# A change to a kernel

A Trainium2 kernel in raw Bass. Each change is traced through the code before it is run; then its result is given, and at the end why.

## The inputs

From the reference program:

~~~python
kernel_name = 'mk_macaron_d2_jaxref_r8_8c9dd1'
~~~

The reference program's inputs, by name, type and shape:

~~~text
L0_attn_x: float32 [4, 512, 128]
L0_attn_W_qkv: float32 [128, 3072]
L0_attn_RF: float32 [16, 64, 64]
L0_attn_W_out: float32 [1024, 128]
L0_attn_b_out: float32 [128]
L0_ffn_w_gate: float32 [16, 128]
L0_ffn_w1_e: float32 [16, 64, 128]
L0_ffn_w3_e: float32 [16, 64, 128]
L0_ffn_w2_e: float32 [16, 128, 64]
L0_ffn_w1_s: float32 [128, 128]
L0_ffn_w3_s: float32 [128, 128]
L0_ffn_w2_s: float32 [128, 128]
L1_attn_w_qkv: float32 [128, 3072]
L1_attn_w_o: float32 [1024, 128]
L1_attn_log_p: float32 [16, 1, 1]
L1_attn_log_a: float32 [16, 1, 1]
L1_attn_w1: float32 [32, 32]
L1_attn_b1: float32 [32]
L1_attn_w2: float32 [32, 16]
L1_attn_b2: float32 [16]
L1_ffn_Wg: float32 [128, 512]
L1_ffn_bg: float32 [512]
L1_ffn_Wu: float32 [128, 512]
L1_ffn_bu: float32 [512]
L1_ffn_Wd: float32 [512, 128]
L1_ffn_bd: float32 [128]
L1_ffn_Wq: float32 [128, 512]
L1_ffn_keys: float32 [4, 64, 2, 64]
L1_ffn_down_embed: float32 [512, 128]
L1_ffn_up_embed: float32 [512, 128]
~~~

## The kernel

This version passes the check below. Parts that the changes do not touch are left out, as marked.

~~~python
from contextlib import ExitStack
from concourse import bass, mybir
F32 = mybir.dt.float32
F16 = mybir.dt.float16
BF16 = mybir.dt.bfloat16
ALU = mybir.AluOpType
ACT = mybir.ActivationFunctionType
AX_X = mybir.AxisListType.X
class Lane:
    def __init__(self, sem):
        self.sem = sem
        self.items = []
        self.n = 0
    def add(self, fn, after=(), mark=True):
        self.items.append((fn, tuple(after), mark))
        if mark:
            self.n += 1
        return (self.sem, self.n)
    def issue(self, eng):
        seen = {}
        for fn, after, mark in self.items:
            for sem, value in after:
                if seen.get(sem.name, 0) < value:
                    eng.wait_ge(sem, value)
                    seen[sem.name] = value
            ins = fn(eng)
            if mark:
                ins.then_inc(self.sem, 1)
class Slot:
    def __init__(self, ap):
        self.ap = ap
        self.free = []
    def take(self):
        waits, self.free = self.free, []
        return waits
class Ring:
    def __init__(self, slots):
        self.slots = slots
        self.i = 0
    def next(self):
        s = self.slots[self.i % len(self.slots)]
        self.i += 1
        return s
def build(nc, t, out):
    with ExitStack() as ctx:
        def sb(name, shape, dt=F32):
            return ctx.enter_context(nc.sbuf_tensor(name, shape, dt))
        def sem(name):
            return ctx.enter_context(nc.semaphore(name))
        pe, act, dve, pool, sp = (Lane(sem(n)) for n in ("s_pe", "s_act", "s_dve", "s_pool", "s_sp"))
        PS = [Slot(ctx.enter_context(nc.psum_tensor(f"ps{i}", [128, 512], F32))) for i in range(8)]
# ... lines 52 to 54 left out
        idf = sb("idf", [128, 128])
        idb = sb("idb", [128, 128], BF16)
        ones = sb("ones", [128, 128])
        tri = sb("tri", [128, 4, 4])
        small = sb("small", [128, 1024])
        park = sb("park", [128, 4096])
        def half(a, n):
            return park[:, a:a + n // 2].bitcast(F16)
        wgu_h, wgu_l = half(0, 1024), half(512, 1024)
        wk_h, wk_l = half(1024, 512), half(1280, 512)
        de_h, de_l = half(1536, 512), half(1792, 512)
        wdue = park[:, 2048:3072].rearrange("p (b n) -> p b n", b=8)
        parked = nc.dram_tensor("parked", (128, 3072), F32, kind="Internal").ap()
        bgu = sb("bgu", [128, 8])
        rows = sb("rows", [1, 256])
        wa_h, wa_l = sb("wa_h", [128, 5120], F16), sb("wa_l", [128, 5120], F16)
        wo_h, wo_l = sb("wo_h", [128, 1024], F16), sb("wo_l", [128, 1024], F16)
        cs = sb("cs", [128, 2, 512])
        ws_h, ws_l = sb("ws_h", [128, 128], F16), sb("ws_l", [128, 128], F16)
        idh = sb("idh", [128, 128], F16)
        w2b = sb("w2b", [128, 64])
        b1c = sb("b1c", [128, 1])
        b2r = sb("b2r", [128, 1])
        ct_h, ct_l = sb("ct_h", [128, 640], F16), sb("ct_l", [128, 640], F16)
        pa = sb("pa", [128, 4])
        pab = sb("pab", [128, 2, 16])
        b2b = sb("b2b", [128, 16])
        reg0 = sb("reg0", [128, 8192])
        o = 0
        def r0(n, dt=F32):
            nonlocal o
            w = n if dt == F32 else n // 2
            v = reg0[:, o:o + w]
            o += w
            return v if dt == F32 else v.bitcast(dt)
        w13_h, w13_l = r0(2304, F16), r0(2304, F16)
        w2 = r0(1152).rearrange("p (b n) -> p b n", b=9)
        wg_h, wg_l = r0(16, F16), r0(16, F16)
        wq_h, wq_l = r0(1024, F16), r0(1024, F16)
        wkr_h, wkr_l = r0(1024, F16), r0(1024, F16)
        wv_h, wv_l = r0(1024, F16), r0(1024, F16)
        wout = r0(1024).rearrange("p (b n) -> p b n", b=8)
        sel = r0(1024, BF16)[0:48, :].rearrange("p (b n) -> p b n", b=8)
        assert o <= 8192
        kn = reg0[:, :].rearrange("p (h v) -> p h v", h=16)
        NW = 24608
        work = sb("work", [128, NW])
        def wk(a, n, dt=F32):
            assert a + n <= NW
            v = work[:, a:a + n]
            return v if dt == F32 else v.bitcast(dt)
        ctb = wk(23000, 1024, BF16)[0:48, :]
        def mm(o_, l, r, start, stop, after=(), mark=False):
            return pe.add(lambda e: e.matmul(o_, l, r, start=start, stop=stop), after, mark)
        def tp(o_, i_, ident, after=(), mark=False):
            return pe.add(lambda e: e.transpose(o_, i_, ident), after, mark)
        def af(o_, i_, f, after=(), **kw):
            return act.add(lambda e: e.activation(o_, i_, f, **kw), after)
        def tt(lane, o_, a, b, op, after=()):
            return lane.add(lambda e: e.tensor_tensor(o_, a, b, op), after)
        def ts(lane, o_, a, s1, s2, op0, op1=None, after=()):
            if op1 is None:
                return lane.add(lambda e: e.tensor_scalar(o_, a, s1, None, op0), after)
            return lane.add(lambda e: e.tensor_scalar(o_, a, s1, s2, op0, op1), after)
        def stt(o_, a, s, b, op0, op1, after=(), **kw):
            return dve.add(lambda e: e.scalar_tensor_tensor(out=o_, in0=a, scalar=s, in1=b, op0=op0, op1=op1, **kw),
                           after)
        def cp(lane, o_, i_, after=()):
            return lane.add(lambda e: e.tensor_copy(o_, i_), after)
        def red(o_, i_, op, after=()):
            return dve.add(lambda e: e.tensor_reduce(o_, i_, AX_X, op), after)
        def ms(lane, o_, v, after=()):
            return lane.add(lambda e: e.memset(o_, v), after)
        loads = {}
        def load(key, dst, src, after=(), lane=sp):
            if key not in loads:
                loads[key] = [sem(f"l_{key}"), 0]
            s = loads[key]
            s[1] += 16
            sm = s[0]
            lane.add(lambda e: e.dma_start(dst, src).then_inc(sm, 16), after, False)
        def got(key):
            return (loads[key][0], loads[key][1])
        xin = t["x"].rearrange("b (q p) d -> p (b q) d", p=128)
# ... lines 139 to 141 left out
        st = 14000
# ... lines 143 to 149 left out
        s_qk = wk(st + 2320, 2048).rearrange("p (b n) -> p b n", b=16)
        s_wv = wk(st + 4368, 1024)
        s_rf = wk(st + 5392, 1024).rearrange("p (b n) -> p b n", b=8)
        load("a0", s_qk, t["wqkT"])
        load("a0", s_rf, t["rf"])
        load("a0", s_wv, t["wv0"])
        load("a0", wout, t["wout"])
        s_gu = wk(st + 6416, 1024)
        s_wqT = wk(st + 7440, 512).rearrange("p (b n) -> p b n", b=4)
        s_key = wk(st + 7952, 512).rearrange("p (b n) -> p b n", b=4)
        s_de = wk(st + 8464, 512)
        load("f1", s_gu, t["wgu"])
        load("f1", s_wqT, t["wqT"])
# ... lines 163 to 166 left out
        load("f1", rows[:, :], t["rows"])
        load("a1", cs[:, :, :], t["c_rope"])
        load("a1", w2b[:, :], t["w2b"])
        load("a1", b1c[:, :], t["b1c"])
        load("a1", b2r[64:128, :], t["b2r"])
        load("a1", pa[:, 0:1], t["lp_c"])
        load("a1", pa[:, 1:2], t["la_c"])
        load("a1", pab[:, :, :], t["pab"])
        load("a1", b2b[:, :], t["b2b"])
        k_ones = ms(dve, ones[:, :], 1.0)
        k_idb = cp(dve, idb[:, :], idf[:, :], [got("id")])
        k_idh = cp(dve, idh[:, :], idf[:, :], [got("id")])
        k_idf = got("id")
        k_sel = cp(dve, sel.rearrange("p b n -> p (b n)"), wk(23000, 1024)[0:48, :], [got("cst")])
        def split(hi, lo, src, after, lane):
            a = af(hi, src, ACT.Copy, after)
            return tt(lane, lo, src, hi, ALU.subtract, [a, *after])
        k_gate = split(wg_h, wg_l, s_gate, [got("w13")], dve)
        k_w13 = split(w13_h, w13_l, s_w13, [got("w13")], dve)
        k_wv = split(wv_h, wv_l, s_wv, [got("a0")], pool)
        k_gu = split(wgu_h, wgu_l, s_gu, [got("f1")], pool)
        k_de = split(de_h, de_l, s_de, [got("f1")], pool)
        def fold(dst_h, dst_l, lefts, rights, n, after, ring):
            done = []
            for q in range(n):
# ... lines 192 to 196 left out
                h, l = dst_h[:, 512 * q:512 * q + 512], dst_l[:, 512 * q:512 * q + 512]
                a = af(h, bk.ap[:, :], ACT.Copy, [m])
                d = tt(dve, l, bk.ap[:, :], h, ALU.subtract, [a, m])
                bk.free = [d]
                done.append(d)
            return done[-1]
        mv = small[:, 0:32].rearrange("p (t s) -> p t s", s=2)
        rs = small[:, 32:96].rearrange("p (k t) -> p k t", t=16)
        bst = small[:, 96:192].rearrange("p (t s) -> p t s", s=6)
        XH = [Slot(park[:, 3072 + 512 * i:3584 + 512 * i].rearrange("p (t d) -> p t d", t=4)) for i in range(2)]
        xh_ring = Ring(XH)
        xt_free = []
        EPS = 1e-5
        def layernorm(x_ready, banks):
            nonlocal xt_free
            xt_wait, xt_free = xt_free, []
            done = []
            ring = Ring(banks)
            for c in range(4):
                r = slice(4 * c, 4 * c + 4)
                for i in range(4 * c, 4 * c + 4):
                    b = dve.add(lambda e, i=i: e.bn_stats(bst[:, i, :], x[:, i, :]), x_ready[c])
                for i in range(4 * c, 4 * c + 4):
                    a = dve.add(lambda e, i=i: e.bn_aggr(mv[:, i, :], bst[:, i, :]), [b])
                v = ts(dve, rs[:, 0, r], mv[:, r, 1], EPS, None, ALU.add, after=[a])
                s = af(rs[:, 1, r], rs[:, 0, r], ACT.Sqrt, [v])
                i0 = dve.add(lambda e, r=r: e.reciprocal(rs[:, 2, r], rs[:, 1, r]), [s])
                n1 = tt(dve, rs[:, 1, r], rs[:, 2, r], rs[:, 2, r], ALU.mult, [i0])
                n2 = tt(dve, rs[:, 1, r], rs[:, 1, r], rs[:, 0, r], ALU.mult, [n1])
                n3 = ts(dve, rs[:, 1, r], rs[:, 1, r], -0.5, 1.5, ALU.mult, ALU.add, [n2])
                n4 = tt(dve, rs[:, 2, r], rs[:, 2, r], rs[:, 1, r], ALU.mult, [n3])
                xs = xh_ring.next()
                w = xs.take()
                for j in range(4):
                    i = 4 * c + j
                    h = ts(dve, xs.ap[:, j, :], x[:, i, :], mv[:, i, 0:1], rs[:, 2, i:i + 1], ALU.subtract,
                           ALU.mult, [n4, *w])
                bk = ring.next()
                w = bk.take()
                for j in range(4):
                    m = tp(bk.ap[:, 128 * j:128 * j + 128], xs.ap[:, j, :], idf[:, :], [h, k_idf, *w], j == 3)
                xs.free = [m]
                s_ = slice(512 * c, 512 * c + 512)
                a = af(xth[:, s_], bk.ap[:, :], ACT.Copy, [m, *xt_wait])
                d = tt(dve, xtl[:, s_], bk.ap[:, :], xth[:, s_], ALU.subtract, [a, m, *xt_wait])
                bk.free = [d]
                done.append(d)
            return done
        def proj_t(o_, wh, wl, c, after, mark=True):
            s_ = slice(512 * c, 512 * c + 512)
            mm(o_, wh, xth[:, s_], True, False, after)
            mm(o_, wh, xtl[:, s_], False, False)
            return mm(o_, wl, xth[:, s_], False, True, mark=mark)
        def proj_n(o_, wh, wl, i, after, mark=True):
            s_ = slice(128 * i, 128 * i + 128)
            mm(o_, xth[:, s_], wh, True, False, after)
            mm(o_, xth[:, s_], wl, False, False)
            return mm(o_, xtl[:, s_], wh, False, True, mark=mark)
# ... lines 255 to 278 left out
        def ffn0(x_ready):
            nonlocal ct_free, xt_free
            H = [Slot(wk(4608 * i, 4608).rearrange("p (b n) -> p b n", b=9)) for i in range(2)]
            SG = Ring([Slot(wk(9216 + 512 * i, 512)) for i in range(3)])
            HU = Ring([Slot(wk(10752 + 512 * i, 512)) for i in range(3)])
            xt = layernorm(x_ready, [PS[7], PS[6]])
            G = wk(12288, 1600)
            S = G[:, 0:256].rearrange("p (t e) -> p t e", t=16)
# ... lines 287 to 367 left out
            def down(c, h_done):
                bk = PS[6]
                w = bk.take()
                for j in range(4):
                    for b_ in range(9):
                        m = mm(bk.ap[:, 128 * j:128 * j + 128], H[c % 2].ap[:, b_, 128 * j:128 * j + 128], w2[:, b_, :],
                               b_ == 0, b_ == 8, [h_done, got("w2"), *w], j == 3 and b_ == 8)
                H[c % 2].free = [m]
                xv = x[:, 4 * c:4 * c + 4, :].rearrange("p t d -> p (t d)")
                f = stt(xv, bk.ap[:, :], 0.5, xv, ALU.mult, ALU.add, [m])
                bk.free = [f]
                x_done.append([f])
                return m
# ... lines 381 to 389 left out
        def attn0(x_ready):
            nonlocal ct_free, xt_free
            PK = wk(0, 4096).rearrange("p (t n) -> p t n", t=4)
            VV = wk(4096, 4096).rearrange("p (t n) -> p t n", t=4)
            PQ = wk(8192, 4096).rearrange("p (b n) -> p b n", b=8)
            KVT = wk(12288, 1024).rearrange("p (b n) -> p b n", b=8)
            KW = wk(13312, 1024).rearrange("p (b n) -> p b n", b=8)
            KS = wk(14336, 16).rearrange("p (b n) -> p b n", b=8)
            NR = wk(14352, 64).rearrange("p (t e) -> p t e", t=4)
# ... lines 399 to 502 left out
        def ffn1(x_ready):
            nonlocal xt_free
            PT = wk(0, 8192).rearrange("p (b n) -> p b n", b=4)
            HF = [Slot(wk(8192 + 4096 * i, 4096).rearrange("p (b n) -> p b n", b=8)) for i in range(2)]
            SG = Ring([Slot(wk(16384 + 512 * i, 512)) for i in range(2)])
            SM = Ring([Slot(wk(17408 + 512 * i, 512)) for i in range(2)])
            DD = Ring([Slot(wk(18432 + 2048 * i, 2048)) for i in range(1)])
            EE = Ring([Slot(wk(20480 + 512 * i, 512)) for i in range(3)])
            PP = Ring([Slot(wk(22016 + 512 * i, 512)) for i in range(2)])
            TK = Ring([Slot(wk(23040 + 400 * i, 400)) for i in range(2)])
# ... lines 513 to 516 left out
            def back(i, pp, f):
                bk = tr.next()
                w = bk.take()
                for q in range(4):
                    m = tp(bk.ap[:, 128 * q:128 * q + 128], pp.ap[:, 128 * q:128 * q + 128], idf[:, :], [f, *w], q == 3)
                pp.free = [m]
                a = af(PT[:, :, 128 * i:128 * i + 128], bk.ap[:, :].rearrange("p (b n) -> p b n", b=4), ACT.Copy,
                       [m, *work_free])
                bk.free = [a]
                ptd.append(a)
# ... lines 527 to 617 left out
            def down(c, h_done):
                bk = PS[6]
                w = bk.take()
                for j in range(4):
                    o_ = bk.ap[:, 128 * j:128 * j + 128]
                    mm(o_, ones[0:1, :], rows[0:1, 128:256], True, False, [got("f1"), k_ones, *w])
                    for b_ in range(8):
                        m = mm(o_, HF[c % 2].ap[:, b_, 128 * j:128 * j + 128], wdue[:, b_, :], False, b_ == 7,
                               [h_done, k_fold1], j == 3 and b_ == 7)
                HF[c % 2].free = [m]
                xv = x[:, 4 * c:4 * c + 4, :].rearrange("p t d -> p (t d)")
                f = stt(xv, bk.ap[:, :], 0.5, xv, ALU.mult, ALU.add, [m])
                bk.free = [f]
                x_done.append([f])
                return m
            hd = [None] * 4
            for c in range(5):
                if c < 4:
                    hd[c] = up(c)
                if c > 0:
                    m = down(c - 1, hd[c - 1])
            xt_free = [m]
            return x_done, [m, x_done[-1][0], dh[3]]
        def tables1():
            w = [*work_free, got("a1"), got("dst")]
            dn = wk(0, 512)
            dt_ = wk(512, 640)
            tmp = wk(1152, 8192).rearrange("p (h v) -> p h v", h=16)
            kt, w1d, w1k = wk(9344, 640), wk(9984, 128), wk(10112, 128)
            z = af(pa[:, 0:2], pa[:, 0:2], ACT.Exp, w)
            z = af(pab[:, :, :], pab[:, :, :], ACT.Exp, w)
            z = af(pa[:, 0:2], pa[:, 0:2], ACT.Ln, [z], bias=1.0)
            z = af(pab[:, :, :], pab[:, :, :], ACT.Ln, [z], bias=1.0)
            a = af(kt, dt_, ACT.Ln, [z, *w], scale=pa[:, 1:2], bias=1.0)
            n0 = ts(dve, pa[:, 2:3], pa[:, 0:1], -1.0, None, ALU.mult, after=[z])
            n1 = ts(dve, pab[:, 0, :], pab[:, 0, :], -1.0, None, ALU.mult, after=[z])
            k1 = ts(dve, kt, kt, pa[:, 2:3], None, ALU.mult, after=[a, n0])
            d = tt(dve, w1k[0:64, :], w1k[0:64, :], w1d[0:64, :], ALU.subtract, w)
            h = af(ws_h[:, :], w1d, ACT.Copy, w)
            e = tt(dve, ws_l[:, :], w1d, ws_h[:, :], ALU.subtract, [h])
            done = [e]
            for bk, r in ((PS[4], slice(0, 512)), (PS[6], slice(512, 640))):
                v = bk.ap[:, 0:r.stop - r.start]
                m = mm(v, w1k[0:64, :], kt[0:64, r], True, True, [d, k1, *bk.take()], True)
                h = af(ct_h[:, r], v, ACT.Copy, [m])
                e = tt(dve, ct_l[:, r], v, ct_h[:, r], ALU.subtract, [h, m])
                bk.free = [e]
                done.append(e)
            bk = PS[5]
            m = mm(bk.ap[:, 0:1], w1d[64:128, :], b2r[64:128, :], True, True, [*w, *bk.take()], True)
            e = tt(dve, b1c[:, :], b1c[:, :], bk.ap[:, 0:1], ALU.subtract, [m])
            bk.free = [e]
            done.append(e)
            for h in range(16):
                a = af(tmp[:, h, :], dn, ACT.Ln, [z, *w], scale=pab[:, 1, h:h + 1], bias=1.0)
                k2 = ts(dve, kn[:, h, :], tmp[:, h, :], pab[:, 0, h:h + 1], b2b[:, h:h + 1], ALU.mult, ALU.add,
                        [a, n1, *reg0_free])
            return [*done, k2]
        def attn1(x_ready):
            nonlocal xt_free
            tabs = tables1()
            FA = wk(0, 8192)
            QH, QL, KH, KL = (wk(8192 + 2048 * i, 2048, F16).rearrange("p (b n) -> p b n", b=8) for i in range(4))
            vx = sb("vx", [128, 2, 2, 16, 65], F16)
            VX = [(vx[:, i, 0], vx[:, i, 1]) for i in range(2)]
            VX += [tuple(wk(16384 + 1040 * i + 520 * j, 520, F16).rearrange("p (h d) -> p h d", h=16)
                         for j in range(2)) for i in range(2)]
            TB = Ring([Slot(wk(18464 + 256 * i, 256, F16)) for i in range(4)])
            HL = Ring([Slot(v.rearrange("p (g s n) -> p g s n", g=8, s=2))
                       for v in (wk(19488, 512, F16), wk(20000, 512, F16), half(3072, 1024), half(3584, 1024))])
            GB = Ring([Slot(wk(20512 + 512 * i, 512)) for i in range(4)])
            PB = Ring([Slot(park[:, 512 * i:512 * i + 512]) for i in range(4)])
            TP = Ring([Slot(v) for v in (wk(22560, 512, F16), half(2048, 1024), half(2560, 1024))])
            mxc = wk(23072, 256).rearrange("p (h q) -> p h q", h=16)
            OO = wk(23584, 1024)
            mx = small[:, 832:848]
            rd = small[:, 848:864]
            xt = layernorm(x_ready, [PS[7], PS[6]])
            for v in VX:
                ms(dve, v[0][:, :, 64:65], 1.0, work_free)
                v1 = ms(dve, v[1][:, :, 64:65], 0.0, work_free)
            qk_ring = Ring([PS[0], PS[1]])
            tr = Ring([PS[2], PS[3]])
            gr = Ring([PS[4], PS[5]])
            pv_ring = Ring([PS[6], PS[7], PS[4], PS[5]])
            wf = [*work_free, *tabs]
            for b_ in PB.slots + HL.slots + TP.slots:
                b_.free = [*xt, *x_ready[3], *wf]
            ident = idf[:, :]
            st = {"qt": [], "vx": [], "oo": [], "mx": [], "mc": [], "v": None, "q": {}, "f": [[]] * 16}
            x_done = [[] for _ in range(4)]
            def project_qk(c, b0, b1, on):
                def step(p, off, hi, lo, b0, b1, lane):
                    n = off + 128 * p
                    m0 = proj_t(b0.ap[:, :], wa_h[:, n:n + 128], wa_l[:, n:n + 128], c, [xt[c], *k_wa, *b0.take()])
                    n += 1024
                    m1 = proj_t(b1.ap[:, :], wa_h[:, n:n + 128], wa_l[:, n:n + 128], c, b1.take())
                    ra, rb = PB.next(), PB.next()
                    a = tt(dve, ra.ap, b0.ap[:, :], cs[:, 0, :], ALU.mult, [m0, got("a1"), *ra.take()])
                    b = tt(dve, rb.ap, b1.ap[:, :], cs[:, 1, :], ALU.mult, [m1, *rb.take()])
                    b0.free = [a]
                    b1.free = [b]
                    q_ = tt(pool, ra.ap, ra.ap, rb.ap, ALU.add, [a, b])
                    rb.free = [q_]
                    h = af(hi[:, p, :], ra.ap, ACT.Copy, [q_, *st["qt"], *wf])
                    l = tt(lane, lo[:, p, :], ra.ap, hi[:, p, :], ALU.subtract, [h, q_, *st["qt"], *wf])
                    ra.free = [l]
                    st["q"][lane.sem.name] = l
                i = 0
                for p in range(8):
                    for off, hi, lo in ((0, QH, QL), (2048, KH, KL)):
                        r = (p, off, hi, lo, b0.next(), b1.next(), on[i % len(on)])
                        i += 1
                        yield lambda r=r: step(*r)
            def project_v(c):
                pr = Ring([PS[0], PS[1]])
                for j in range(4):
                    for n in range(2):
                        bk = pr.next()
                        s_ = slice(4096 + 512 * n, 4096 + 512 * n + 512)
                        m = proj_n(bk.ap[:, :], wa_h[:, s_], wa_l[:, s_], 4 * c + j, bk.take())
                        hi, lo = (v[:, 8 * n:8 * n + 8, 0:64] for v in VX[j])
                        v = bk.ap[:, :].rearrange("p (h d) -> p h d", h=8)
                        h = af(hi, v, ACT.Copy, [m, *st["vx"], *wf])
                        v_ = tt(dve, lo, v, hi, ALU.subtract, [h, m, *st["vx"], *wf])
                        bk.free = [v_]
                st["v"] = v_
            class Unit:
                pass
            def score(u, h):
                J, i0 = u.J, u.i0
                bk = qk_ring.next()
                r = slice(64 * (h % 2), 64 * (h % 2) + 64)
                qh, ql, kh, kl = QH[r, h // 2, i0:i0 + 128], QL[r, h // 2, i0:i0 + 128], KH[r, h // 2, 0:J], \
                    KL[r, h // 2, 0:J]
                mm(bk.ap[:, 0:J], ql, kh, True, False, [*st["q"].values(), *bk.take()])
                mm(bk.ap[:, 0:J], qh, kh, False, False)
                m = mm(bk.ap[:, 0:J], qh, kl, False, True, mark=True)
                u.s0 = stt(u.F[:, 0:J // 4, h, :], bk.ap[:, 0:J].rearrange("p (a b) -> p a b", b=4), 0.125,
                           kn[:, h, 512 - J:512].rearrange("p (a b) -> p a b", b=4), ALU.mult, ALU.add,
                           [m, *st["f"][h], *wf])
                bk.free = [u.s0]
                st["qt"] = [m]
            def cut(u, q):
                hl = HL.next()
                w = hl.take()
                v = u.FL[:, 512 * q:512 * q + 512].rearrange("p (g n) -> p g n", g=8)
                a = af(hl.ap[:, :, 0, :], v, ACT.Copy, [u.s0, *w])
                b = tt(pool, hl.ap[:, :, 1, :], v, hl.ap[:, :, 0, :], ALU.subtract, [a, u.s0, *w])
                return hl, b
            def turn(hl, b, k):
                tb, bk = TB.next(), tr.next()
                v = bk.ap[:, 0:256].bitcast(F16)
                w = bk.take()
                for g in range(4):
                    n = 128 * (3 - g)
                    m_ = tp(v[:, n:n + 128], hl.ap[:, 4 * k + g].rearrange("p s n -> p (s n)"), idh[:, :],
                            [b, k_idh, *w], g == 3)
                if k == 1:
                    hl.free = [m_]
                c_ = cp(dve, tb.ap, v, [m_, *tb.take()])
                bk.free = [c_]
                return tb, c_
            def sliding(tab, n):
                v = tab[:, n:n + 128]
                return bass.AP(v.tensor, v.offset, [[640, 128], [4, 4], [1, 128]])
            def hidden_mix(u, h, m):
                def out_(g):
                    bk, w, k, gb, z = m
                    n, f = 256 * k + 64 * g, 128 * (3 - g)
                    return mm(bk.ap[:, n:n + 64], gb.ap[:, f:f + 128], w2b[:, :], True, True, [z, *w], g == 3)
                m_ = hb = None
                if h:
                    q, k, tb, ready = h
                    bk = gr.next()
                    o4 = bk.ap[:, :].rearrange("p (g n) -> p g n", g=4)
                    n = 128 + u.i0 - 32 * q - 16 * k - 12
                    w = [*bk.take(), *tabs, k_idh]
                for g in range(4):
                    if h:
                        if g < 2:
                            mm(o4, idh[:, :], sliding((ct_h, ct_l)[g], n), g == 0, False, w)
                        else:
                            e = mm(bk.ap[:, :], (ws_h, ws_l)[g - 2][:, :], tb.ap, False, g == 3, [ready], g == 3)
                    if m:
                        m_ = out_(g)
                if m:
                    m[3].free = [m_]
                if h:
                    tb.free = [e]
                    gb = GB.next()
                    z = af(gb.ap, bk.ap[:, :], ACT.Gelu, [e, *gb.take()], bias=b1c[:, 0:1])
                    bk.free = [z]
                    hb = (gb, z)
                return hb, m_
            def mlp(u, fill):
                nq = 4 * (u.it + 1)
                order = list(range(nq - 4, nq)) + list(range(nq - 4))
                steps = [(q, k) for q in order for k in range(2)]
                cuts = [cut(u, q) for q in order[:2]]
                ta, hb, late, u.marks = [], [], [], []
                for n in range(len(steps) + 3):
                    if n < len(steps):
                        q, k = steps[n]
                        if k == 0 and n // 2 + 2 < len(order):
                            cuts.append(cut(u, order[n // 2 + 2]))
                        ta.append(turn(*cuts[n // 2], k))
                    h = m = None
                    if 1 <= n <= len(steps):
                        h = (*steps[n - 1], *ta[n - 1])
                    if n >= 3:
                        q, k = steps[n - 3]
                        if k == 0:
                            wb = qk_ring.next()
                            ww = wb.take()
                        m = (wb, ww, k, *hb[n - 3])
                    r, m_ = hidden_mix(u, h, m)
                    if 1 <= n and fill:
                        fill.pop(0)()
                    if r:
                        hb.append(r)
                    if n >= 3 and k == 1:
                        fv = u.FL[:, 512 * q:512 * q + 512]
                        f_ = tt(dve, fv, fv, wb.ap[:, :], ALU.add, [m_, cuts[(n - 3) // 2][1]])
                        wb.free = [f_]
                        v = fv.rearrange("p (a h b) -> p a h b", h=16, b=4)
                        if q >= nq - 4:
                            d = 32 * q - u.i0
                            f_ = pool.add(lambda e, v=v, d=d: e.affine_select(
                                out=v, in_=v, compare_op=ALU.is_ge, fill=-3.0e38, base=-d,
                                pattern=[[-4, 8], [0, 16], [-1, 4]], channel_multiplier=1), [f_])
                            u.marks.append(f_)
                        late.append((q, v, f_))
                        if len(late) > 2 and q < nq - 4 or len(late) > 4:
                            peak(late.pop(0), u)
                while fill:
                    fill.pop(0)()
                for r in late:
                    peak(r, u)
                u.marks.append(f_)
            def peak(r, u):
                q, v, f = r
                u.mc = dve.add(lambda e: e.tensor_reduce(mxc[:, :, q], v.rearrange("p a h b -> p h a b"),
                                                         mybir.AxisListType.XY, ALU.max), [f, *st["mc"]])
            def window(u, nxt):
                J, it, c = u.J, u.it, u.c
                nq = 4 * (it + 1)
                b = red(mx, mxc[:, :, 0:nq], ALU.max, [u.mc, *st["mx"]])
                st["mc"] = [b]
                b = ts(dve, mx, mx, -1.0, None, ALU.mult, after=[b])
                ex, tps = [], []
                for k in range(20):
                    if k < 16:
                        pb = PB.next()
                        e_ = af(pb.ap[:, 0:J].rearrange("p (a b) -> p a b", b=4), u.F[:, 0:J // 4, k, :], ACT.Exp,
                                [b, *u.marks, *pb.take()], bias=mx[:, k:k + 1])
                        ex.append((pb, e_))
                        st["f"][k] = [e_]
                    if 1 <= k <= 16:
                        pb, e_ = ex[k - 1]
                        bk, tb = tr.next(), TP.next()
                        w = bk.take()
                        for jt in range(it + 1):
                            m = tp(bk.ap[:, 128 * jt:128 * jt + 128], pb.ap[:, 128 * jt:128 * jt + 128], ident,
                                   [e_, *w], jt == it)
                        pb.free = [m]
                        tps.append((tb, halves(bk, tb, J, m)))
                    if nxt and 1 <= k <= 16:
                        score(nxt, k - 1)
                    if 2 <= k <= 17:
                        h = k - 2
                        tb, a = tps[h]
                        if h % 4 == 0:
                            pvb = pv_ring.next()
                            w = pvb.take()
                        o_ = pvb.ap[:, 65 * (h % 4):65 * (h % 4) + 65]
                        for jt in range(it + 1):
                            n = 128 * jt
                            vh, vl = VX[jt][0][:, h, :], VX[jt][1][:, h, :]
                            mm(o_, tb.ap[:, 512 + n:640 + n], vh, jt == 0, False, [a, st["v"], v1, *w])
                            mm(o_, tb.ap[:, n:n + 128], vh, False, False)
                            m = mm(o_, tb.ap[:, n:n + 128], vl, False, jt == it, mark=jt == it)
                        tb.free = [m]
                        if h % 4 == 3:
                            v = pvb.ap[:, 0:260].rearrange("p (h d) -> p h d", h=4)
                            r_ = rd[:, h - 3:h + 1]
                            a = dve.add(lambda e, v=v, r_=r_: e.reciprocal(r_, v[:, :, 64]), [m])
                            o2 = OO[:, 64 * (h - 3):64 * h + 64].rearrange("p (h d) -> p h d", h=4)
                            u.b = tt(dve, o2, v[:, :, 0:64], r_.unsqueeze(2).to_broadcast([128, 4, 64]),
                                     ALU.mult, [a, *st["oo"], *wf])
                            pvb.free = [u.b]
                st["mx"] = [ex[-1][1]]
                st["vx"] = [m]
            def halves(bk, tb, J, m):
                h = af(tb.ap[:, 0:J], bk.ap[:, 0:J], ACT.Copy, [m, *tb.take()])
                l = tt(dve, tb.ap[:, 512:512 + J], bk.ap[:, 0:J], tb.ap[:, 0:J], ALU.subtract, [h, m])
                bk.free = [l]
                return l
            def project_out(u):
                c, it, b = u.c, u.it, u.b
                tbs = []
                def turned(q):
                    bk, tb = tr.next(), TP.next()
                    w = bk.take()
                    for i in range(4):
                        n = 512 * q + 128 * i
                        m = tp(bk.ap[:, 128 * i:128 * i + 128], OO[:, n:n + 128], ident, [b, *w], i == 3)
                    tbs.append((tb, halves(bk, tb, 512, m)))
                    st["oo"] = [m]
                def product():
                    bk = PS[7]
                    w = bk.take()
                    o_ = bk.ap[:, 0:128]
                    for q in range(2):
                        tb, a = tbs[q]
                        for i in range(4):
                            n, r = 128 * i, slice(512 * q + 128 * i, 512 * q + 128 * i + 128)
                            mm(o_, tb.ap[:, 512 + n:640 + n], wo_h[:, r], q == 0 and i == 0, False, [a, *k_wa, *w])
                            mm(o_, tb.ap[:, n:n + 128], wo_h[:, r], False, False)
                            m = mm(o_, tb.ap[:, n:n + 128], wo_l[:, r], False, q == 1 and i == 3, mark=i == 3)
                        tb.free = [m]
                    xv = x[:, 4 * c + it, :]
                    f = tt(dve, xv, o_, xv, ALU.add, [m])
                    bk.free = [f]
                    x_done[c].append(f)
                    u.end = [m, f]
                return [lambda: turned(0), lambda: turned(1), product]
            def unit(c, it):
                u = Unit()
                u.c, u.it, u.i0, u.J = c, it, 128 * it, 128 * (it + 1)
                u.FL = FA[:, 0:16 * u.J]
                u.F = u.FL.rearrange("p (a h b) -> p a h b", h=16, b=4)
                return u
            units = [unit(c, it) for c in range(4) for it in range(4)]
            for f in project_qk(0, Ring([PS[0], PS[1]]), Ring([PS[4], PS[5]]), [dve, pool]):
                f()
            for h in range(16):
                score(units[0], h)
            project_v(0)
            fill = []
            for u, nxt in zip(units, [*units[1:], None]):
                if u.it == 3 and u.c < 3:
                    for f in project_qk(u.c + 1, Ring([PS[6]]), Ring([PS[7]]), [pool]):
                        fill += [f, lambda: None]
                mlp(u, fill)
                window(u, nxt)
                if nxt and nxt.it == 0:
                    project_v(nxt.c)
                fill = project_out(u)
            for f in fill:
                f()
            prev = u
            m_v = st["v"]
            xt_free = [m_v]
            return x_done, prev.end
        work_free, reg0_free = [], []
        k_rf = got("a0")
        fr = Ring([PS[1], PS[2]])
        fold(wq_h, wq_l, [s_qk[:, p, :] for p in range(8)], [s_rf[:, p, :] for p in range(8)], 2, [k_rf], fr)
        k_fold0 = fold(wkr_h, wkr_l, [s_qk[:, 8 + p, :] for p in range(8)], [s_rf[:, p, :] for p in range(8)], 2,
                       [k_rf], fr)
        k_fold1 = fold(wk_h, wk_l, [s_wqT[:, p, :] for p in range(4)], [s_key[:, p, :] for p in range(4)], 1,
                       [got("f1")], fr)
        xr, free = ffn0([[got(f"x{c}")] for c in range(4)])
        k_wa = []
        stage = Ring([Slot(wk(16400 + 1024 * i, 1024)) for i in range(6)])
        for i in range(5):
            s_ = stage.next()
            load(f"wa{i}", s_.ap, t["wa"][:, 1024 * i:1024 * i + 1024], [k_fold1, k_fold0, k_de, k_gu, k_wv])
            k_wa.append(split(wa_h[:, 1024 * i:1024 * i + 1024], wa_l[:, 1024 * i:1024 * i + 1024], s_.ap,
                              [got(f"wa{i}")], pool))
        s_ = stage.next()
        load("wo", s_.ap, t["wo"], [k_fold1, k_fold0, k_de, k_gu, k_wv])
        k_wa.append(split(wo_h[:, :], wo_l[:, :], s_.ap, [got("wo")], pool))
        work_free = free
        xr, free = attn0(xr)
        work_free = free
        xr, free = ffn0(xr)
        work_free = [*free, *k_wa]
        reg0_free = free
        xr, free = ffn1(xr)
        work_free = free
        load("dst", wk(0, 512), t["c_dn"], work_free)
        load("dst", wk(512, 640), t["c_dt"], work_free)
        load("dst", wk(9984, 128), t["w1d"], work_free)
        load("dst", wk(10112, 128)[0:64, :], t["w1k"], work_free)
        s_park = sem("s_park")
        sp.add(lambda e: e.dma_start(parked, park[:, 0:3072]).then_inc(s_park, 16), [k_gu, k_de, k_fold1, got("f1")],
               False)
        xr, free = attn1([[*w_, (s_park, 16)] for w_ in xr])
        work_free = free
        load("back", park[:, 0:3072], parked, [(s_park, 16), *free])
        k_gu = k_de = k_fold1 = got("back")
        xr, free = ffn1(xr)
        od = out.rearrange("b (q p) d -> p (b q) d", p=128)
        s_out = sem("s_out")
        for c in range(4):
            sp.add(lambda e, c=c: e.dma_start(od[:, 4 * c:4 * c + 4, :], x[:, 4 * c:4 * c + 4, :]).then_inc(s_out, 16),
                   xr[c], False)
        sp.add(lambda e: e.wait_ge(s_out, 64), (), False)
        block = ctx.enter_context(nc.Block())
        @block.sync
        def _(e):
            sp.issue(e)
        @block.tensor
        def _(e):
            pe.issue(e)
        @block.scalar
        def _(e):
            act.issue(e)
        @block.vector
        def _(e):
            dve.issue(e)
        @block.gpsimd
        def _(e):
            pool.issue(e)
def _layout(i):
# ... lines 1035 to 1043 left out
    def pairs(a):
        b = np.zeros((a.shape[0] // 2, 128, 128), f4)
        b[:, :64, :64] = a[0::2]
        b[:, 64:, 64:] = a[1::2]
        return b.transpose(1, 0, 2)
# ... lines 1049 to 1061 left out
    def turned(a):
        return a.reshape(128, 16, 2, 32)[:, :, ::-1].reshape(128, 1024)
# ... lines 1064 to 1066 left out
    def spaced(a):
        b = np.zeros((a.shape[0], 4, a.shape[1], 4), f4)
        for j in range(4):
            b[:, j, :, j] = a
        return b.reshape(a.shape[0] * 4, a.shape[1] * 4)
# ... lines 1072 to 1077 left out
    t["b2b"] = np.tile(g["L1_attn_b2"][None], (128, 1))
    lp, la = g["L1_attn_log_p"].reshape(16), g["L1_attn_log_a"].reshape(16)
    t["lp_c"] = np.tile(np.repeat(lp, 4), 2)[:, None]
    t["la_c"] = np.tile(np.repeat(la, 4), 2)[:, None]
    t["pab"] = np.tile(np.stack([lp, la])[None], (128, 1, 1))
# ... lines 1083 to 1086 left out
    t["c_tri"] = np.tile((q[None, :] < q[:, None]).astype(f4)[None], (128, 1, 1))
# ... lines 1088 to 1091 left out
    t["c_rope"] = np.stack([np.tile(np.cos(emb).astype(f4).T, (2, 1)),
                            np.tile((np.sin(emb).astype(f4) * sign).T, (2, 1))], axis=1)
# ... lines 1094 to 1097 left out
def kernel(**inputs):
# ... lines 1099 to 1104 left out
    for name, a in _layout(inputs).items():
        arrays[f"in_{name}_dram"] = a
        t[name] = nc.dram_tensor(f"in_{name}_dram", a.shape, _mybir.dt.from_np(a.dtype), kind="ExternalInput").ap()
    o = nc.dram_tensor("out_0_dram", (4, 512, 128), _mybir.dt.float32, kind="ExternalOutput").ap()
# ... lines 1109 to 1112 left out
~~~

## The check

Each version is built for the chip and then run in the instruction-level simulator with its race detector on. The run must end, and the outputs must be finite and agree with the reference within bounds. A version can fail by a data race, a semaphore race, a deadlock, NaN or inf, wrong values, a read of memory that it has not written, or a refusal by the build. The simulator fills memory that was never written with NaN and refuses most reads of bytes that still belong to an earlier tile.

## Change 1, to the kernel above

~~~diff
--- before.py
+++ after.py
@@ -79,6 +79,7 @@
         pa = sb("pa", [128, 4])
         pab = sb("pab", [128, 2, 16])
         b2b = sb("b2b", [128, 16])
+        scr = sb("scr", [128, 2080])
         reg0 = sb("reg0", [128, 8192])
         o = 0
         def r0(n, dt=F32):
@@ -173,6 +174,10 @@
         load("a1", pa[:, 1:2], t["la_c"])
         load("a1", pab[:, :, :], t["pab"])
         load("a1", b2b[:, :], t["b2b"])
+        load("dst", scr[:, 0:640], t["c_dt"])
+        load("dst", scr[:, 640:1152], t["c_dn"])
+        load("dst", scr[:, 1152:1280], t["w1d"])
+        load("dst", scr[0:64, 1280:1408], t["w1k"])
         k_ones = ms(dve, ones[:, :], 1.0)
         k_idb = cp(dve, idb[:, :], idf[:, :], [got("id")])
         k_idh = cp(dve, idh[:, :], idf[:, :], [got("id")])
@@ -638,17 +643,14 @@
                     m = down(c - 1, hd[c - 1])
             xt_free = [m]
             return x_done, [m, x_done[-1][0], dh[3]]
-        def tables1():
-            w = [*work_free, got("a1"), got("dst")]
-            dn = wk(0, 512)
-            dt_ = wk(512, 640)
-            tmp = wk(1152, 8192).rearrange("p (h v) -> p h v", h=16)
-            kt, w1d, w1k = wk(9344, 640), wk(9984, 128), wk(10112, 128)
+        def tables1(w):
+            w = [*w, got("a1"), got("dst")]
+            kt, dn, w1d, w1k = (scr[:, a:b] for a, b in ((0, 640), (640, 1152), (1152, 1280), (1280, 1408)))
             z = af(pa[:, 0:2], pa[:, 0:2], ACT.Exp, w)
             z = af(pab[:, :, :], pab[:, :, :], ACT.Exp, w)
             z = af(pa[:, 0:2], pa[:, 0:2], ACT.Ln, [z], bias=1.0)
             z = af(pab[:, :, :], pab[:, :, :], ACT.Ln, [z], bias=1.0)
-            a = af(kt, dt_, ACT.Ln, [z, *w], scale=pa[:, 1:2], bias=1.0)
+            a = af(kt, kt, ACT.Ln, [z, *w], scale=pa[:, 1:2], bias=1.0)
             n0 = ts(dve, pa[:, 2:3], pa[:, 0:1], -1.0, None, ALU.mult, after=[z])
             n1 = ts(dve, pab[:, 0, :], pab[:, 0, :], -1.0, None, ALU.mult, after=[z])
             k1 = ts(dve, kt, kt, pa[:, 2:3], None, ALU.mult, after=[a, n0])
@@ -669,16 +671,15 @@
             bk.free = [e]
             done.append(e)
             for h in range(16):
-                a = af(tmp[:, h, :], dn, ACT.Ln, [z, *w], scale=pab[:, 1, h:h + 1], bias=1.0)
-                k2 = ts(dve, kn[:, h, :], tmp[:, h, :], pab[:, 0, h:h + 1], b2b[:, h:h + 1], ALU.mult, ALU.add,
-                        [a, n1, *reg0_free])
+                a = af(kn[:, h, :], dn, ACT.Ln, [z, *w, *reg0_free], scale=pab[:, 1, h:h + 1], bias=1.0)
+                k2 = ts(pool, kn[:, h, :], kn[:, h, :], pab[:, 0, h:h + 1], b2b[:, h:h + 1], ALU.mult, ALU.add,
+                        [a, n1])
             return [*done, k2]
         def attn1(x_ready):
             nonlocal xt_free
-            tabs = tables1()
             FA = wk(0, 8192)
             QH, QL, KH, KL = (wk(8192 + 2048 * i, 2048, F16).rearrange("p (b n) -> p b n", b=8) for i in range(4))
-            vx = sb("vx", [128, 2, 2, 16, 65], F16)
+            vx = scr[:, :].bitcast(F16).rearrange("p (i s h d) -> p i s h d", i=2, s=2, h=16)
             VX = [(vx[:, i, 0], vx[:, i, 1]) for i in range(2)]
             VX += [tuple(wk(16384 + 1040 * i + 520 * j, 520, F16).rearrange("p (h d) -> p h d", h=16)
                          for j in range(2)) for i in range(2)]
@@ -690,6 +691,8 @@
             TP = Ring([Slot(v) for v in (wk(22560, 512, F16), half(2048, 1024), half(2560, 1024))])
             mxc = wk(23072, 256).rearrange("p (h q) -> p h q", h=16)
             OO = wk(23584, 1024)
+            dummy = small[:, 864:865]
+            z0 = [ms(dve, dummy, 0.0)]
             mx = small[:, 832:848]
             rd = small[:, 848:864]
             xt = layernorm(x_ready, [PS[7], PS[6]])
@@ -701,18 +704,18 @@
             gr = Ring([PS[4], PS[5]])
             pv_ring = Ring([PS[6], PS[7], PS[4], PS[5]])
             wf = [*work_free, *tabs]
-            for b_ in PB.slots + HL.slots + TP.slots:
+            for b_ in PB.slots + HL.slots + TP.slots + GB.slots:
                 b_.free = [*xt, *x_ready[3], *wf]
             ident = idf[:, :]
             st = {"qt": [], "vx": [], "oo": [], "mx": [], "mc": [], "v": None, "q": {}, "f": [[]] * 16}
             x_done = [[] for _ in range(4)]
-            def project_qk(c, b0, b1, on):
+            def project_qk(c, b0, b1, turning, on):
                 def step(p, off, hi, lo, b0, b1, lane):
                     n = off + 128 * p
                     m0 = proj_t(b0.ap[:, :], wa_h[:, n:n + 128], wa_l[:, n:n + 128], c, [xt[c], *k_wa, *b0.take()])
                     n += 1024
                     m1 = proj_t(b1.ap[:, :], wa_h[:, n:n + 128], wa_l[:, n:n + 128], c, b1.take())
-                    ra, rb = PB.next(), PB.next()
+                    ra, rb = turning.next(), turning.next()
                     a = tt(dve, ra.ap, b0.ap[:, :], cs[:, 0, :], ALU.mult, [m0, got("a1"), *ra.take()])
                     b = tt(dve, rb.ap, b1.ap[:, :], cs[:, 1, :], ALU.mult, [m1, *rb.take()])
                     b0.free = [a]
@@ -753,17 +756,21 @@
                 mm(bk.ap[:, 0:J], ql, kh, True, False, [*st["q"].values(), *bk.take()])
                 mm(bk.ap[:, 0:J], qh, kh, False, False)
                 m = mm(bk.ap[:, 0:J], qh, kl, False, True, mark=True)
+                u.scores.append((h, bk, m))
+                st["qt"] = [m]
+            def add_bias(u):
+                J = u.J
+                h, bk, m = u.scores.pop(0)
                 u.s0 = stt(u.F[:, 0:J // 4, h, :], bk.ap[:, 0:J].rearrange("p (a b) -> p a b", b=4), 0.125,
                            kn[:, h, 512 - J:512].rearrange("p (a b) -> p a b", b=4), ALU.mult, ALU.add,
                            [m, *st["f"][h], *wf])
                 bk.free = [u.s0]
-                st["qt"] = [m]
-            def cut(u, q):
+            def cut(u, q, lane=pool):
                 hl = HL.next()
                 w = hl.take()
                 v = u.FL[:, 512 * q:512 * q + 512].rearrange("p (g n) -> p g n", g=8)
                 a = af(hl.ap[:, :, 0, :], v, ACT.Copy, [u.s0, *w])
-                b = tt(pool, hl.ap[:, :, 1, :], v, hl.ap[:, :, 0, :], ALU.subtract, [a, u.s0, *w])
+                b = tt(lane, hl.ap[:, :, 1, :], v, hl.ap[:, :, 0, :], ALU.subtract, [a, u.s0, *w])
                 return hl, b
             def turn(hl, b, k):
                 tb, bk = TB.next(), tr.next()
@@ -810,11 +817,12 @@
                     bk.free = [z]
                     hb = (gb, z)
                 return hb, m_
-            def mlp(u, fill):
+            def mlp(u, nxt, fill):
                 nq = 4 * (u.it + 1)
                 order = list(range(nq - 4, nq)) + list(range(nq - 4))
                 steps = [(q, k) for q in order for k in range(2)]
-                cuts = [cut(u, q) for q in order[:2]]
+                cuts = [cut(u, q, lane) for q, lane in zip(order[:2], (dve, pool))]
+                af(dummy, dummy, ACT.Gelu, z0)
                 ta, hb, late, u.marks = [], [], [], []
                 for n in range(len(steps) + 3):
                     if n < len(steps):
@@ -832,7 +840,7 @@
                             ww = wb.take()
                         m = (wb, ww, k, *hb[n - 3])
                     r, m_ = hidden_mix(u, h, m)
-                    if 1 <= n and fill:
+                    if 1 <= n and len(fill) > 1:
                         fill.pop(0)()
                     if r:
                         hb.append(r)
@@ -850,6 +858,9 @@
                         late.append((q, v, f_))
                         if len(late) > 2 and q < nq - 4 or len(late) > 4:
                             peak(late.pop(0), u)
+                af(dummy, dummy, ACT.Exp, z0)
+                if nxt:
+                    score(nxt, 0)
                 while fill:
                     fill.pop(0)()
                 for r in late:
@@ -883,7 +894,12 @@
                         pb.free = [m]
                         tps.append((tb, halves(bk, tb, J, m)))
                     if nxt and 1 <= k <= 16:
-                        score(nxt, k - 1)
+                        if k < 16:
+                            score(nxt, k)
+                        add_bias(nxt)
+                    if k == 14:
+                        out_steps = project_out(u)
+                        out_steps.pop(0)()
                     if 2 <= k <= 17:
                         h = k - 2
                         tb, a = tps[h]
@@ -908,15 +924,17 @@
                             pvb.free = [u.b]
                 st["mx"] = [ex[-1][1]]
                 st["vx"] = [m]
+                return out_steps
             def halves(bk, tb, J, m):
                 h = af(tb.ap[:, 0:J], bk.ap[:, 0:J], ACT.Copy, [m, *tb.take()])
                 l = tt(dve, tb.ap[:, 512:512 + J], bk.ap[:, 0:J], tb.ap[:, 0:J], ALU.subtract, [h, m])
                 bk.free = [l]
                 return l
             def project_out(u):
-                c, it, b = u.c, u.it, u.b
+                c, it = u.c, u.it
                 tbs = []
                 def turned(q):
+                    b = u.b
                     bk, tb = tr.next(), TP.next()
                     w = bk.take()
                     for i in range(4):
@@ -945,25 +963,26 @@
             def unit(c, it):
                 u = Unit()
                 u.c, u.it, u.i0, u.J = c, it, 128 * it, 128 * (it + 1)
+                u.scores = []
                 u.FL = FA[:, 0:16 * u.J]
                 u.F = u.FL.rearrange("p (a h b) -> p a h b", h=16, b=4)
                 return u
             units = [unit(c, it) for c in range(4) for it in range(4)]
-            for f in project_qk(0, Ring([PS[0], PS[1]]), Ring([PS[4], PS[5]]), [dve, pool]):
+            for f in project_qk(0, Ring([PS[0], PS[1]]), Ring([PS[4], PS[5]]), Ring(PB.slots + GB.slots), [dve, pool]):
                 f()
             for h in range(16):
                 score(units[0], h)
+                add_bias(units[0])
             project_v(0)
             fill = []
             for u, nxt in zip(units, [*units[1:], None]):
                 if u.it == 3 and u.c < 3:
-                    for f in project_qk(u.c + 1, Ring([PS[6]]), Ring([PS[7]]), [pool]):
-                        fill += [f, lambda: None]
-                mlp(u, fill)
-                window(u, nxt)
+                    for f in project_qk(u.c + 1, Ring([PS[6]]), Ring([PS[7]]), PB, [pool]):
+                        fill[-1:-1] = [f, lambda: None]
+                mlp(u, nxt, fill)
+                fill = window(u, nxt)
                 if nxt and nxt.it == 0:
                     project_v(nxt.c)
-                fill = project_out(u)
             for f in fill:
                 f()
             prev = u
@@ -995,12 +1014,9 @@
         xr, free = ffn0(xr)
         work_free = [*free, *k_wa]
         reg0_free = free
+        tabs = tables1([])
         xr, free = ffn1(xr)
         work_free = free
-        load("dst", wk(0, 512), t["c_dn"], work_free)
-        load("dst", wk(512, 640), t["c_dt"], work_free)
-        load("dst", wk(9984, 128), t["w1d"], work_free)
-        load("dst", wk(10112, 128)[0:64, :], t["w1k"], work_free)
         s_park = sem("s_park")
         sp.add(lambda e: e.dma_start(parked, park[:, 0:3072]).then_inc(s_park, 16), [k_gu, k_de, k_fold1, got("f1")],
                False)
~~~

### Trace

1. The diff, hunk by hunk.
 - `scr` [128, 2080] F32 is added. It takes over the bytes of `vx` (2·2·16·65 F16 = 8320 B = 2080·4 B), so growth is zero.
 - Four `dst` loads move to the start and target `scr`.
 - `tables1(w)` reads `scr`, writes the logs straight into `kn`, and moves the affine step to the pool lane. It now runs before the first `ffn1`.
 - `vx` becomes a view of `scr`.
 - `dummy = small[:, 864:865]` and `z0` are added, with ACT Gelu and Exp on `dummy` in each `mlp`.
 - `GB` slots get initial waits and join the turning ring of `project_qk(0)`.
 - `score` is split into `score` and `add_bias`. The first cut goes to dve.
 - `score(nxt, 0)` moves into `mlp`, and `project_out` starts inside `window` at k == 14.
 - `fill` is spliced with `fill[-1:-1]`.

2. Who writes `scr` before its readers? Key `dst` receives 4·16 = 64, and `got("dst")` is evaluated inside `tables1`, after all four loads, so the wait is for 64. `w1k` is loaded on rows 0:64 and read only as `w1k[0:64, :]`. Columns 0:640, 640:1152, 1152:1280 and 1280:1408 match the loads.

3. Can `kn` overwrite live `reg0` weights? The ACT write now carries `*reg0_free`, the end of the second `ffn0`. That function's return is left out. The second `ffn1` already runs after `kn` has replaced `reg0`, so `ffn1` needs nothing there. The pool `ts` waits `[a, n1]` and touches SBUF only, which GpSimd may do.

4. Can `vx` memsets overwrite table inputs too early? They wait `work_free`, which holds the last matmul of `ffn1`. That matmul follows the table matmuls on PE, whose matmuls complete in program order by the Trainium skill's page on TensorE. Its inputs come from ACT work queued behind the 16 reads of `dn`. The later V copies wait `wf`, which includes `tabs`. This closes.

5. The score banks: `score(nxt, 0)` takes one of PS[0]/PS[1]. Window k = 1 issues score 1, then `add_bias` pops head 0; k = 2 reuses head 0's bank, whose `free` is already `[u.s0]`. At k = 15, score 15 is issued and head 14 popped; at k = 16 only head 15 is popped. That makes 16 scores and 16 pops. The F layout is 64a + 4h + b for any J, and `st["f"][h]` is set at k = h, before `add_bias` at k = h + 1.

6. Are chunk c+1's projections emitted before `score(nxt, 0)`? `fill` enters as `[turned(1), product]` and becomes 1 + 32 + 1 = 34 entries. The loop for it = 3 has 35 trips, and n = 1..34 can pop 33 entries under `len(fill) > 1`. So all projections precede the score, and `product` follows it.

7. The `TP` ring has three slots. Let b be its counter at the start of a window. Heads at k = 1..14 take b..b+13. The k == 14 block runs `out_steps.pop(0)()`, which is `turned(0)`, taking b+14. Its old holder b+11 is head 11, freed at k = 13. Then k = 15 takes b+15 and k = 16 takes b+16, with holders 12 and 13 freed at k = 14 and 15.

8. Next comes `turned(1)`, at n = 1 of the next `mlp`, taking b+17. Since b+17 ≡ b+14 (mod 3), it receives the slot of `turned(0)`. Only `product` sets `tb.free = [m]` for that slot, and `product` has not been emitted. So `take()` returns `[]`, and `halves` overwrites heads 0–7 with heads 8–15. `product` then multiplies `tbs[0]` by `wo_h[:, 0:512]` using the wrong data, for every unit. The last unit also runs `turned(1)` before `product`.

9. Does that overwrite race? In units 0–14 the ACT write waits for a transpose that waits for a `tr` bank freed by a DVE subtract later than the one in `turned(0)`. Before reaching `product`, PE has waited on DVE copies later than both writes. In these units the accesses are ordered, so there the effect is finite wrong values, not a race.

10. `dummy`: `z0` is one memset to 0.0, emitted once. ACT then runs `af(dummy, dummy, ACT.Gelu, z0)` and `af(dummy, dummy, ACT.Exp, z0)` in place. Does ACT read its own output unordered? Between the two, the third `hidden_mix` matmul waits for the first Gelu through `gr` (two banks), and ACT waits for that matmul. Between Exp and the next Gelu, `halves` waits for transposes of later exps. These chains close it as a race. Whether an earlier phase uses column 864 of `small` is left out.

11. What values does `dummy` take? It is never reset.
 - Unit 0: Gelu(0) = 0, Exp = 1.
 - Unit 1: Gelu(1) = 0.841, Exp = 2.32.
 - Unit 2: Gelu = 2.30, Exp ≈ 9.93.
 - Unit 3: Gelu ≈ 9.93, Exp ≈ 20600.
 - Unit 4: Gelu ≈ 20600, and Exp(20600) exceeds fp32, giving +inf.

 All 16 units run this, so inf is written during chunk 1. The Trainium skill's ScalarE page describes Exp as going to +Inf for an infinite input, so later trips keep it. No output reads `dummy`, so this inf matters as a value met on the way.

12. Remaining places: `GB` slots carry frees into `GB.next()`. `cut` on dve waits for its ACT half. `tabs` is bound in `build` before `attn1` is called. `u.b` is read when `turned` runs; at k = 14 heads 0–11 are done, which covers columns 0:512. No wait cycle appears.

13. Weighing: two faults hold on every schedule. The `TP` slot clash gives wrong attention output. The compounding `dummy` reaches inf at the fifth unit, during the run, so it should be met first where intermediate values are checked. If only outputs are examined, the failure would read as wrong values. The forecast is a non-finite value on the way.

Verdict before the run: it produces NaN or inf (chance of passing: 3 in 100).

### Result

The version produced NaN or inf.

~~~text
NonfiniteError: dt.float32@small_set+864:[[1024, 128], [1, 1]]_acted has 128 nonfinite elements, 100%
~~~

## Trying a fix

Step 11 found it: `small_set+864` is `dummy`, one column on 128 partitions, and all 128 elements overflow through repeated in-place activations. Feeding both from constant `ones` stops the growth. Step 8's hidden `TP` clash is mended too: `turned(0)` moves past head 15's slot.

~~~diff
--- before.py
+++ after.py
@@ -823,5 +823,5 @@
                 steps = [(q, k) for q in order for k in range(2)]
                 cuts = [cut(u, q, lane) for q, lane in zip(order[:2], (dve, pool))]
-                af(dummy, dummy, ACT.Gelu, z0)
+                af(dummy, ones[:, 0:1], ACT.Gelu, z0)
                 ta, hb, late, u.marks = [], [], [], []
                 for n in range(len(steps) + 3):
@@ -859,5 +859,5 @@
                         if len(late) > 2 and q < nq - 4 or len(late) > 4:
                             peak(late.pop(0), u)
-                af(dummy, dummy, ACT.Exp, z0)
+                af(dummy, ones[:, 0:1], ACT.Exp, z0)
                 if nxt:
                     score(nxt, 0)
@@ -898,5 +898,5 @@
                             score(nxt, k)
                         add_bias(nxt)
-                    if k == 14:
+                    if k == 16:
                         out_steps = project_out(u)
                         out_steps.pop(0)()
~~~

`dummy` now holds only Gelu(1) or Exp(1), and the wait on `z0` also covers the earlier DVE write of `ones`. At k == 16 head 15 takes b+15, `turned(0)` b+16 and `turned(1)` b+17: distinct slots, whose old holders are freed in time. `u.b` still covers columns 0:512. The remaining risk is a fault in later units or a left-out use of column 864, so passing is likely. Chance of passing: 85 in 100.

The patched version passed the check.

The run confirms that both mends together pass; it was not run on a chip, and neither mend was tested alone. The patch cures the feedback and, by the code, the slot clash; `turned(0)` now starts two trips later than in the change, still inside `window`. "`dummy` now holds only Gelu(1) or Exp(1)" is false before the first Gelu: it holds 0.0, a value that nothing now reads. Other uses of column 864 rest on left-out lines.

## Why change 1 failed

The rule comes from the check: an activation's result on the way must be finite even if no output reads it. An activation that feeds itself needs a fresh input each trip, unless its value stays finite over all trips. Before the change no operand was activated in place once per unit.

The slot clash has its own rule, from `Ring` and `Slot`: a slot may come round again only after the reader of its last holder has been emitted and has set `free`. Before the change `project_out` took its two slots next to each other, after head 15.

For the inf alone only the checker objects: the printed lines read `dummy` only in these two calls, and the Trainium skill's ScalarE page lets an infinite input give a result, not a fault. By the code, the slot clash would make the output wrong on a chip as well.

The trace in hindsight. Step 11 decided the result, and the message settles the doubt of step 13 that intermediate values might go unchecked. It names no unit, so the fifth unit is the trace's arithmetic.

Step 9 is wrong in one detail: in units 0 to 14 the `tr` bank that `turned(1)` takes was freed by the copy `c_` in `turn`, not by a subtract. That copy is still later on DVE than the subtract of `turned(0)`, so its conclusion stands for those units.

The slot clash of steps 7 and 8 is real by the code, but no run shows it; the patched version lacks it. Steps 3, 4 and 10 rest in part on left-out lines: the return of `ffn0`, the body of `up` in `ffn1` and other uses of `small`.

To carry over. When a scratch operand is activated in place inside a loop but initialised once outside it, iterate its value over all trips until it settles or overflows, even if no output reads it. When a ring user is moved, recount the slots taken until its delayed reader.
